# A change to a kernel

A Trainium2 kernel in raw Bass. Each change is traced through the code before it is run; then its result is given, and at the end why.

## The kernel

This version passes the check below.

~~~python
from contextlib import ExitStack
import concourse.bass as bass
from concourse import mybir
F32 = mybir.dt.float32
F32R = mybir.dt.float32r
I32 = mybir.dt.int32
U32 = mybir.dt.uint32
ALU = mybir.AluOpType
ACT = mybir.ActivationFunctionType
P = 128
N_TABLES = 26
N_FEATURES = N_TABLES + 1
PAD = 32
QUARTERS = 4
JQ = P // QUARTERS
GATHER_GROUP = 4
ONE_HOT_TABLES = [0, 10, 11, 16, 18, 23]
GATHERED_TABLES = [n for n in range(N_TABLES) if n not in ONE_HOT_TABLES]
N_ONE_HOT = len(ONE_HOT_TABLES)
N_GATHERED = len(GATHERED_TABLES)
SLOTS = [0] + [n + 1 for n in ONE_HOT_TABLES] + [n + 1 for n in GATHERED_TABLES]
LANES = 4
BLOCKS = -(-N_FEATURES // LANES)
BLOCK_ROWS = [min(LANES * c + LANES - 1, N_FEATURES - 1) for c in range(BLOCKS)]
BLOCK_AT = [sum(BLOCK_ROWS[:c]) for c in range(BLOCKS)]
PAIR_ROWS = sum(BLOCK_ROWS)
def dlrm_tower(nc, dense, ids_gather, ids_one_hot, tables, w_dense, w_pairs, b1, w2, b2, w3, out):
    batch = dense.shape[0]
    tiles = batch // P
    rows = tables[ONE_HOT_TABLES[0]].shape[0]
    KR = 125
    chunks = rows // KR
    hidden1 = w_dense.shape[2]
    hidden2 = w2.shape[1]
    n1, n2 = hidden1 // P, hidden2 // P
    assert all(tables[n].shape[0] == rows for n in ONE_HOT_TABLES) and rows == KR * chunks
    moved = 1 + N_GATHERED
    groups = [range(a, min(a + GATHER_GROUP, moved)) for a in range(0, moved, GATHER_GROUP)]
    NG = len(groups)
    act_groups = len(range(0, NG, 2))
    dve_groups = NG - act_groups
    assert NG == N_ONE_HOT
    HALF = JQ // 2
    def slot(m):
        return 0 if m == 0 else N_ONE_HOT + m
    with ExitStack() as ctx:
        def sb(name, shape, dt=F32):
            return ctx.enter_context(nc.sbuf_tensor(name, shape, dt))
        def psum(name, shape):
            return ctx.enter_context(nc.psum_tensor(name, shape, F32))
        def sem(name):
            return ctx.enter_context(nc.semaphore(name))
        ident = sb("ident", [P, P])
        row_id = sb("row_id", [KR, chunks])
        idx = sb("idx", [P, tiles, N_GATHERED], I32)
        ids_all = sb("ids_all", [KR, N_ONE_HOT, batch], I32)
        table = sb("table", [KR, N_ONE_HOT, chunks, P])
        table_hi = [sb(f"table_hi{i}", [KR, chunks, P], F32R) for i in range(2)]
        table_lo = [sb(f"table_lo{i}", [KR, chunks, P], F32R) for i in range(2)]
        one_hot = [sb(f"one_hot{i}", [KR, chunks, batch], F32R) for i in range(2)]
        looked_up = sb("looked_up", [P, N_ONE_HOT, batch])
        e = sb("e", [P, moved, P])
        eT = sb("eT", [P, P, PAD])
        gram = sb("gram", [P, LANES * BLOCKS, JQ])
        pairs_t = sb("pairs_t", [P, QUARTERS, PAIR_ROWS])
        pairs = sb("pairs", [PAIR_ROWS, LANES, P])
        wd = sb("wd", [P, 2, hidden1])
        wd_sum = sb("wd_sum", [P, hidden1])
        wp = sb("wp", [PAIR_ROWS, LANES, hidden1])
        w2s = sb("w2s", [P, n1, hidden2])
        w3s = sb("w3s", [P, n2])
        b1s = sb("b1s", [P, n1])
        b2s = sb("b2s", [P, n2])
        h1 = sb("h1", [P, n1, P])
        h2 = sb("h2", [P, n2, P])
        y = sb("y", [1, batch])
        ps_x = [psum(f"ps_x{i}", [P, GATHER_GROUP, P]) for i in range(2)]
        ps_g = [psum(f"ps_g{i}", [P, 512]) for i in range(2)]
        ps_t = [psum(f"ps_t{i}", [P, 4, P]) for i in range(2)]
        ps_h = [psum(f"ps_h{i}", [P, n1 // 2, P]) for i in range(2)]
        ps_z = [ps_g[i][:, 0:2 * P].rearrange("p (q s) -> p q s", q=2) for i in range(2)]
        ps_h2 = [ps_t[i][:, 0, :] for i in range(n2)]
        ps_y = ps_g[1][0:1, 0:P]
        s_idx = sem("s_idx")
        s_ids_all = [sem(f"s_ids_all{i}") for i in range(N_ONE_HOT)]
        s_table = [sem(f"s_table{i}") for i in range(N_ONE_HOT)]
        s_dense = sem("s_dense")
        s_wd = sem("s_wd")
        s_w = sem("s_w")
        s_wd_sum = sem("s_wd_sum")
        s_eT_read = sem("s_eT_read")
        s_gathered = [sem(f"s_gathered{i}") for i in range(NG)]
        s_const = sem("s_const")
        s_hi = sem("s_hi")
        s_lo = sem("s_lo")
        s_one_hot = sem("s_one_hot")
        s_lookup = sem("s_lookup")
        s_looked_up = sem("s_looked_up")
        s_zero = sem("s_zero")
        s_moved = sem("s_moved")
        s_x_act = sem("s_x_act")
        s_x_dve = sem("s_x_dve")
        s_slots = sem("s_slots")
        s_gram = sem("s_gram")
        s_gram_act = sem("s_gram_act")
        s_gram_dve = sem("s_gram_dve")
        s_turn = sem("s_turn")
        s_turn_act = sem("s_turn_act")
        s_turn_dve = sem("s_turn_dve")
        s_pairs = sem("s_pairs")
        s_pairs_act = sem("s_pairs_act")
        s_pairs_dve = sem("s_pairs_dve")
        s_h1 = sem("s_h1")
        s_h1_act = sem("s_h1_act")
        s_h1_dve = sem("s_h1_dve")
        s_h2 = sem("s_h2")
        s_h2_act = sem("s_h2_act")
        s_h2_dve = sem("s_h2_dve")
        s_y = sem("s_y")
        s_y_row = sem("s_y_row")
        s_out = sem("s_out")
        block = ctx.enter_context(nc.Block())
        @block.sync
        def _(sp):
            for i, n in enumerate(ONE_HOT_TABLES):
                sp.dma_start(ids_all[:, i, :], ids_one_hot[i].partition_broadcast(KR)).then_inc(s_ids_all[i], 16)
                sp.dma_start(table[:, i], tables[n].rearrange("(p c) d -> p c d", c=chunks)).then_inc(s_table[i], 16)
            sp.dma_start(wd[:], w_dense.rearrange("s p n -> p s n")).then_inc(s_wd, 16)
            sp.dma_start(wp[:], w_pairs.rearrange("a p n -> p a n")).then_inc(s_w, 16)
            sp.dma_start(w2s[:], w2.rearrange("(c p) n -> p c n", p=P)).then_inc(s_w, 16)
            sp.dma_start(w3s[:], w3).then_inc(s_w, 16)
            sp.dma_start(b1s[:], b1).then_inc(s_w, 16)
            sp.dma_start(b2s[:], b2).then_inc(s_w, 16)
            for t in range(1, tiles):
                sp.wait_ge(s_moved, NG * (t - 1) + 1)
                sp.dma_start(e[:, 0, :], dense[t * P:(t + 1) * P, :]).then_inc(s_dense, 16)
            sp.wait_ge(s_y_row, tiles)
            sp.dma_start(out.rearrange("b o -> o b"), y[:]).then_inc(s_out, 16)
            sp.wait_ge(s_out, 16)
        @block.gpsimd
        def _(pool):
            pool.memset(ident[:], 0.0).then_inc(s_const, 1)
            pool.iota(row_id[:], [[1, chunks]], base=0, channel_multiplier=chunks,
                      allow_small_or_imprecise_dtypes=True).then_inc(s_const, 1)
            pool.wait_ge(s_const, 1)
            pool.affine_select(out=ident[:], in_=ident[:], compare_op=ALU.not_equal, fill=1.0, base=0,
                               pattern=[[-1, P]], channel_multiplier=1).then_inc(s_const, 1)
            pool.wait_ge(s_idx, 16)
            for t in range(tiles):
                for g, group in enumerate(groups):
                    if t:
                        pool.wait_ge(s_moved, NG * (t - 1) + g + 1)
                    for m in group:
                        if m:
                            pool.indirect_dma_start(
                                e[:, m, :], None, tables[GATHERED_TABLES[m - 1]],
                                bass.IndirectOffsetOnAxis(ap=idx[:, t, m - 1:m].bitcast(U32), axis=0),
                            ).then_inc(s_gathered[g], 16)
        @block.scalar
        def _(act):
            def to_eT(g):
                group = groups[g]
                parts = [(0, 0, 1), (slot(1), 1, len(group))] if g == 0 else [(slot(group[0]), 0, len(group))]
                for at, a, b in parts:
                    last = act.copy(eT[:, :, at:at + b - a].rearrange("p s f -> p f s"), ps_x[0][:, a:b, :])
                last.then_inc(s_x_act, 1)
            def tile(t, more):
                act.wait_ge(s_gram, 2 * t + 1)
                act.copy(gram[:, 0:N_FEATURES, 0:HALF].rearrange("p g j -> p j g"),
                         ps_g[0][:, 0:HALF * N_FEATURES].rearrange("p (j g) -> p j g", g=N_FEATURES)).then_inc(s_gram_act, 1)
                act.wait_ge(s_turn, 2 * t + 1)
                for c in range(4):
                    last = act.copy(pairs_t[:, :, BLOCK_AT[c]:BLOCK_AT[c] + BLOCK_ROWS[c]],
                                    ps_t[0][:, c, :].rearrange("p (q f) -> p q f", f=PAD)[:, :, 0:BLOCK_ROWS[c]])
                last.then_inc(s_turn_act, 1)
                act.wait_ge(s_pairs, t + 1)
                act.copy(pairs[:, :, 0:2 * JQ].rearrange("p a (q j) -> p q a j", j=JQ),
                         ps_z[0][0:PAIR_ROWS].rearrange("p q (a j) -> p q a j", j=JQ)).then_inc(s_pairs_act, 1)
                if more:
                    act.wait_ge(s_eT_read, t + 1)
                    act.wait_ge(s_moved, NG * (t + 1) + 1)
                    to_eT(0)
                act.wait_ge(s_h1, 2 * t + 1)
                for n in range(n1 // 2):
                    act.activation(h1[:, n, :], ps_h[0][:, n, :], ACT.Relu, bias=b1s[:, n:n + 1]).then_inc(s_h1_act, 1)
                for n in range(0, n2, 2):
                    act.wait_ge(s_h2, n2 * t + n + 1)
                    act.activation(h2[:, n, :], ps_h2[n], ACT.Relu, bias=b2s[:, n:n + 1]).then_inc(s_h2_act, 1)
                if more:
                    for g in range(2, NG, 2):
                        act.wait_ge(s_moved, NG * (t + 1) + g + 1)
                        to_eT(g)
            act.dma_start(idx[:], ids_gather.rearrange("t p f -> p t f")).then_inc(s_idx, 16)
            act.dma_start(e[:, 0, :], dense[0:P, :]).then_inc(s_dense, 16)
            for n in range(N_ONE_HOT):
                act.wait_ge(s_table[n], 16)
                if n >= 2:
                    act.wait_ge(s_lookup, n - 1)
                act.activation(table_hi[n % 2][:], table[:, n], ACT.Copy).then_inc(s_hi, 1)
                if n:
                    act.wait_ge(s_lookup, n)
                    act.copy(looked_up[:, n - 1, :], ps_g[(n - 1) % 2][:]).then_inc(s_looked_up, 1)
                if n % 2:
                    act.wait_ge(s_moved, n)
                    to_eT(n - 1)
            act.wait_ge(s_lookup, N_ONE_HOT)
            act.copy(looked_up[:, N_ONE_HOT - 1, :], ps_g[(N_ONE_HOT - 1) % 2][:]).then_inc(s_looked_up, 1)
            act.wait_ge(s_w, 16 * 5)
            with act.Fori(0, tiles - 1) as t:
                tile(t, True)
            tile(tiles - 1, False)
        @block.vector
        def _(dve):
            def to_eT(g):
                group = groups[g]
                at = slot(group[0])
                dve.tensor_copy(eT[:, :, at:at + len(group)].rearrange("p s f -> p f s"),
                                ps_x[1][:, 0:len(group), :]).then_inc(s_x_dve, 1)
            def one_hot_slots(t):
                dve.tensor_copy(eT[:, :, 1:1 + N_ONE_HOT].rearrange("p s f -> p f s"),
                                looked_up[:, :, bass.ts(t, P)]).then_inc(s_slots, 1)
            def tile(t, more):
                dve.wait_ge(s_gram, 2 * t + 2)
                dve.tensor_copy(gram[:, 0:N_FEATURES, HALF:JQ].rearrange("p g j -> p j g"),
                                ps_g[1][:, 0:HALF * N_FEATURES].rearrange("p (j g) -> p j g", g=N_FEATURES)).then_inc(s_gram_dve, 1)
                dve.wait_ge(s_turn, 2 * t + 2)
                for c in range(4, BLOCKS):
                    last = dve.tensor_copy(pairs_t[:, :, BLOCK_AT[c]:BLOCK_AT[c] + BLOCK_ROWS[c]],
                                           ps_t[1][:, c - 4, :].rearrange("p (q f) -> p q f", f=PAD)[:, :, 0:BLOCK_ROWS[c]])
                last.then_inc(s_turn_dve, 1)
                dve.wait_ge(s_pairs, t + 1)
                dve.tensor_copy(pairs[:, :, 2 * JQ:4 * JQ].rearrange("p a (q j) -> p q a j", j=JQ),
                                ps_z[1][0:PAIR_ROWS].rearrange("p q (a j) -> p q a j", j=JQ)).then_inc(s_pairs_dve, 1)
                if more:
                    dve.wait_ge(s_eT_read, t + 1)
                    one_hot_slots(t + 1)
                    dve.wait_ge(s_moved, NG * (t + 1) + 2)
                    to_eT(1)
                dve.wait_ge(s_h1, 2 * t + 2)
                for n in range(n1 // 2, n1):
                    dve.tensor_scalar(h1[:, n, :], ps_h[1][:, n - n1 // 2, :], b1s[:, n:n + 1], 0.0, ALU.add, ALU.max).then_inc(s_h1_dve, 1)
                for n in range(1, n2, 2):
                    dve.wait_ge(s_h2, n2 * t + n + 1)
                    dve.tensor_scalar(h2[:, n, :], ps_h2[n], b2s[:, n:n + 1], 0.0, ALU.add, ALU.max).then_inc(s_h2_dve, 1)
                dve.wait_ge(s_y, t + 1)
                dve.tensor_copy(y[0:1, bass.ts(t, P)], ps_y).then_inc(s_y_row, 1)
                if more:
                    for g in range(3, NG, 2):
                        dve.wait_ge(s_moved, NG * (t + 1) + g + 1)
                        to_eT(g)
            dve.memset(eT[:, :, N_FEATURES:PAD], 0.0).then_inc(s_zero, 1)
            dve.memset(gram[:, N_FEATURES:LANES * BLOCKS, :], 0.0).then_inc(s_zero, 1)
            dve.wait_ge(s_const, 2)
            for n in range(N_ONE_HOT):
                dve.wait_ge(s_ids_all[n], 16)
                if n >= 2:
                    dve.wait_ge(s_lookup, n - 1)
                for c in range(chunks):
                    last = dve.tensor_scalar(one_hot[n % 2][:, c, :], ids_all[:, n, :], row_id[:, c:c + 1], None,
                                             ALU.is_equal)
                last.then_inc(s_one_hot, 1)
                dve.wait_ge(s_hi, n + 1)
                dve.tensor_tensor(table_lo[n % 2][:], table[:, n], table_hi[n % 2][:].bitcast(F32),
                                  ALU.subtract).then_inc(s_lo, 1)
                if n and n % 2 == 0:
                    dve.wait_ge(s_moved, n)
                    to_eT(n - 1)
            dve.wait_ge(s_wd, 16)
            dve.tensor_tensor(wd_sum[:], wd[:, 0, :], wd[:, 1, :], ALU.add).then_inc(s_wd_sum, 1)
            dve.wait_ge(s_moved, NG)
            to_eT(NG - 1)
            dve.wait_ge(s_looked_up, N_ONE_HOT)
            one_hot_slots(0)
            dve.wait_ge(s_w, 16 * 5)
            with dve.Fori(0, tiles - 1) as t:
                tile(t, True)
            tile(tiles - 1, False)
        @block.tensor
        def _(pe):
            def move(t, g):
                if g == 0:
                    pe.wait_ge(s_dense, 16 * t + 16)
                pe.wait_ge(s_gathered[g], 16 * len([m for m in groups[g] if m]) * (t + 1))
                for i, m in enumerate(groups[g]):
                    last = pe.transpose(ps_x[g % 2][:, i, :], e[:, m, :], ident[:])
                last.then_inc(s_moved, 1)
            def move_next(t, g):
                if g % 2 == 0:
                    pe.wait_ge(s_x_act, act_groups * (t + 1) + g // 2)
                else:
                    pe.wait_ge(s_x_dve, dve_groups * (t + 1) + g // 2)
                move(t + 1, g)
            def tile(t, more):
                pe.wait_ge(s_x_act, act_groups * (t + 1))
                pe.wait_ge(s_x_dve, dve_groups * (t + 1))
                pe.wait_ge(s_slots, t + 1)
                for j in range(JQ):
                    at = (j % HALF) * N_FEATURES
                    for q in range(QUARTERS):
                        s = q * JQ + j
                        last = pe.matmul(ps_g[j // HALF][q * PAD:(q + 1) * PAD, at:at + N_FEATURES], eT[:, s, :],
                                         eT[:, s, 0:N_FEATURES], start=True, stop=True, tile_position=(0, q * PAD))
                    if j % HALF == HALF - 1:
                        last.then_inc(s_gram, 1)
                for n in range(n1):
                    last = pe.matmul(ps_h[n // 2][:, n % 2, :], wd_sum[:, n * P:(n + 1) * P], eT[:, :, 0],
                              start=(n % 2 == 0), stop=False, skip_group_check=True)
                last.then_inc(s_eT_read, 1)
                pe.wait_ge(s_gram_act, t + 1)
                pe.wait_ge(s_gram_dve, t + 1)
                for c in range(BLOCKS):
                    last = pe.transpose(ps_t[c // 4][:, c % 4, :],
                                        gram[:, LANES * c:LANES * c + LANES, :].rearrange("p g j -> p (g j)"), ident[:])
                    if c in (3, BLOCKS - 1):
                        last.then_inc(s_turn, 1)
                if more:
                    move_next(t, 0)
                pe.wait_ge(s_turn_act, t + 1)
                pe.wait_ge(s_turn_dve, t + 1)
                for q in range(QUARTERS):
                    last = pe.transpose(ps_z[q // 2][0:PAIR_ROWS, q % 2, :], pairs_t[:, q, :], ident[:])
                last.then_inc(s_pairs, 1)
                if more:
                    move_next(t, 1)
                pe.wait_ge(s_pairs_act, t + 1)
                pe.wait_ge(s_pairs_dve, t + 1)
                for n in range(n1):
                    for a in range(LANES):
                        last = pe.matmul(ps_h[n // 2][:, n % 2, :], wp[:, a, n * P:(n + 1) * P], pairs[:, a, :],
                                         start=False, stop=(a == LANES - 1), skip_group_check=True)
                    if n % 2:
                        last.then_inc(s_h1, 1)
                for n in range(n2):
                    for k in range(n1):
                        if n == 0 and k < n1 // 2:
                            pe.wait_ge(s_h1_act, (n1 // 2) * t + k + 1)
                        elif n == 0:
                            pe.wait_ge(s_h1_dve, (n1 // 2) * t + k - n1 // 2 + 1)
                        last = pe.matmul(ps_h2[n], w2s[:, k, n * P:(n + 1) * P], h1[:, k, :],
                                         start=(k == 0), stop=(k == n1 - 1))
                    last.then_inc(s_h2, 1)
                pe.wait_ge(s_h2_act, t + 1)
                pe.wait_ge(s_h2_dve, t + 1)
                for n in range(n2):
                    last = pe.matmul(ps_y, w3s[:, n:n + 1], h2[:, n, :], start=(n == 0), stop=(n == n2 - 1))
                last.then_inc(s_y, 1)
                if more:
                    for g in range(2, NG):
                        move_next(t, g)
                    pe.wait_ge(s_y_row, t + 1)
            pe.wait_ge(s_const, 3)
            for n in range(N_ONE_HOT):
                pe.wait_ge(s_one_hot, n + 1)
                pe.wait_ge(s_lo, n + 1)
                if n >= 2:
                    pe.wait_ge(s_looked_up, n - 1)
                for i, half in enumerate((table_hi, table_lo)):
                    for c in range(chunks):
                        last = pe.matmul(ps_g[n % 2][:], half[n % 2][:, c, :], one_hot[n % 2][:, c, :],
                                         start=(i == 0 and c == 0), stop=(i == 1 and c == chunks - 1))
                last.then_inc(s_lookup, 1)
                if n >= 2:
                    pe.wait_ge(s_x_act if n % 2 == 0 else s_x_dve, n // 2)
                move(0, n)
            pe.wait_ge(s_looked_up, N_ONE_HOT)
            pe.wait_ge(s_wd_sum, 1)
            pe.wait_ge(s_w, 16 * 5)
            pe.wait_ge(s_zero, 2)
            with pe.Fori(0, tiles - 1) as t:
                tile(t, True)
            tile(tiles - 1, False)
def kernel(**inputs):
    import numpy as np
    import concourse.bacc as bacc
    from concourse.bass_utils import run_bass_kernel_spmd
    nc = bacc.Bacc("TRN2", target_bir_lowering=False, num_devices=1)
    given = {name: np.asarray(a) for name, a in inputs.items()}
    batch = given["ids"].shape[0]
    w1 = given["W_top1"]
    zero_row = w1.shape[0]
    row_of, at = {}, P
    for i in range(N_FEATURES):
        for j in range(i + 1, N_FEATURES):
            row_of[i, j] = at
            at += 1
    order = np.full((LANES, PAIR_ROWS), zero_row)
    for a in range(LANES):
        for c in range(BLOCKS):
            g = LANES * c + a
            for f in range(min(g, N_FEATURES - 1) if g < N_FEATURES else 0):
                order[a, BLOCK_AT[c] + f] = row_of[min(SLOTS[f], SLOTS[g]), max(SLOTS[f], SLOTS[g])]
    w1_padded = np.concatenate([w1, np.zeros((1, w1.shape[1]), w1.dtype)])
    arrays = {
        "dense": given["r_dense_features"],
        "ids_gather": given["ids"][:, GATHERED_TABLES].reshape(batch // P, P, N_GATHERED),
        "ids_one_hot": given["ids"].T[ONE_HOT_TABLES],
        "w_dense": np.stack([w1[:P], w1[-P:]]),
        "w_pairs": w1_padded[order],
        "b1": given["b_top1"].reshape(-1, P).T,
        "w2": given["W_top2"],
        "b2": given["b_top2"].reshape(-1, P).T,
        "w3": given["W_top3"].reshape(-1, P).T,
    }
    arrays.update({f"tbl_{n}": given[f"tbl_{n}"] for n in range(N_TABLES)})
    arrays = {name: np.ascontiguousarray(a) for name, a in arrays.items()}
    ap = {name: nc.dram_tensor(name, a.shape, mybir.dt.from_np(a.dtype), kind="ExternalInput").ap()
          for name, a in arrays.items()}
    out = nc.dram_tensor("y_out", (batch, 1), F32, kind="ExternalOutput").ap()
    dlrm_tower(nc, ap["dense"], ap["ids_gather"], ap["ids_one_hot"], [ap[f"tbl_{n}"] for n in range(N_TABLES)],
               ap["w_dense"], ap["w_pairs"], ap["b1"], ap["w2"], ap["b2"], ap["w3"], out)
    r = run_bass_kernel_spmd(nc, [arrays], core_ids=[0])
    return r.results[0]["y_out"]
~~~

## The check

Each version is built for the chip and then run in the instruction-level simulator with its race detector on. The run must end, and the outputs must be finite and agree with the reference within bounds. A version can fail by a data race, a semaphore race, a deadlock, NaN or inf, wrong values, a read of memory that it has not written, or a refusal by the build. The simulator fills memory that was never written with NaN and refuses most reads of bytes that still belong to an earlier tile.

## Change 1, to the kernel above

~~~diff
--- before.py
+++ after.py
@@ -37,9 +37,37 @@
     moved = 1 + N_GATHERED
     groups = [range(a, min(a + GATHER_GROUP, moved)) for a in range(0, moved, GATHER_GROUP)]
     NG = len(groups)
-    act_groups = len(range(0, NG, 2))
-    dve_groups = NG - act_groups
-    assert NG == N_ONE_HOT
+    SPAN = 2 * P
+    units = [(n, h) for h in range(batch // SPAN) for n in range(N_ONE_HOT)]
+    OH_RING = 4
+    FIRST_JOBS = [("look", 0), ("move", 0), ("look", 1), ("look", 2), ("move", 1), ("look", 3), ("move", 2),
+                  ("look", 4), ("look", 5), ("move", 3), ("look", 6), ("look", 7), ("move", 4), ("move", 5)]
+    FIRST_TILE_JOBS = [[("look", 8)], [("move", 0)], [("move", 1)], [("look", 9)],
+                       [("move", 2), ("look", 10), ("move", 3), ("look", 11), ("move", 4), ("move", 5)]]
+    TILE_JOBS = [[], [("move", 0)], [("move", 1)], [], [("move", 2), ("move", 3), ("move", 4), ("move", 5)]]
+    FIRST_LOOKS = sum(kind == "look" for kind, _ in FIRST_JOBS)
+    LAST_LOOK = FIRST_JOBS.index(("look", N_ONE_HOT - 1)) + 1
+    N_FIRST = len(FIRST_JOBS)
+    N_FIRST_TILE = sum(map(len, FIRST_TILE_JOBS))
+    N_TILE = sum(map(len, TILE_JOBS))
+    assert N_FIRST % 2 == 0 and N_FIRST_TILE % 2 == 0 and N_TILE % 2 == 0
+    def rounds_before(t):
+        if isinstance(t, int) and t == 0:
+            return N_FIRST // 2
+        return N_TILE // 2 * t + (N_FIRST + N_FIRST_TILE - N_TILE) // 2
+    def numbered(rounds, jobs, at=0):
+        return [(2 * rounds + at + i, rounds + (at + i) // 2, (at + i) % 2, kind, what)
+                for i, (kind, what) in enumerate(jobs)]
+    def jobs_at(t, point):
+        lists = FIRST_TILE_JOBS if isinstance(t, int) and t == 0 else TILE_JOBS
+        return numbered(rounds_before(t), lists[point], sum(map(len, lists[:point])))
+    first_jobs = numbered(0, FIRST_JOBS)
+    def move_job(t, g):
+        jobs = first_jobs if t == 0 else [j for point in range(5) for j in jobs_at(t - 1, point)]
+        return next(k for k, _, _, kind, what in jobs if (kind, what) == ("move", g))
+    def look_job(u):
+        jobs = first_jobs + [j for point in range(5) for j in jobs_at(0, point)]
+        return next(k for k, _, _, kind, what in jobs if (kind, what) == ("look", u))
     HALF = JQ // 2
     def slot(m):
         return 0 if m == 0 else N_ONE_HOT + m
@@ -55,9 +83,9 @@
         idx = sb("idx", [P, tiles, N_GATHERED], I32)
         ids_all = sb("ids_all", [KR, N_ONE_HOT, batch], I32)
         table = sb("table", [KR, N_ONE_HOT, chunks, P])
-        table_hi = [sb(f"table_hi{i}", [KR, chunks, P], F32R) for i in range(2)]
-        table_lo = [sb(f"table_lo{i}", [KR, chunks, P], F32R) for i in range(2)]
-        one_hot = [sb(f"one_hot{i}", [KR, chunks, batch], F32R) for i in range(2)]
+        table_hi = [sb(f"table_hi{n}", [KR, chunks, P], F32R) for n in range(N_ONE_HOT)]
+        table_lo = [sb(f"table_lo{n}", [KR, chunks, P], F32R) for n in range(N_ONE_HOT)]
+        one_hot = [sb(f"one_hot{i}", [KR, chunks, SPAN], F32R) for i in range(OH_RING)]
         looked_up = sb("looked_up", [P, N_ONE_HOT, batch])
         e = sb("e", [P, moved, P])
         eT = sb("eT", [P, P, PAD])
@@ -94,10 +122,8 @@
         s_hi = sem("s_hi")
         s_lo = sem("s_lo")
         s_one_hot = sem("s_one_hot")
-        s_lookup = sem("s_lookup")
-        s_looked_up = sem("s_looked_up")
         s_zero = sem("s_zero")
-        s_moved = sem("s_moved")
+        s_x = sem("s_x")
         s_x_act = sem("s_x_act")
         s_x_dve = sem("s_x_dve")
         s_slots = sem("s_slots")
@@ -119,6 +145,13 @@
         s_y = sem("s_y")
         s_y_row = sem("s_y_row")
         s_out = sem("s_out")
+        def copies(kind, what, bank):
+            if kind == "look":
+                n, h = units[what]
+                return [(looked_up[:, n, h * SPAN:(h + 1) * SPAN], bank[:, 0:2, :].rearrange("p a s -> p (a s)"))]
+            group = groups[what]
+            parts = [(0, 0, 1), (slot(1), 1, len(group))] if what == 0 else [(slot(group[0]), 0, len(group))]
+            return [(eT[:, :, at:at + b - a].rearrange("p s f -> p f s"), bank[:, a:b, :]) for at, a, b in parts]
         block = ctx.enter_context(nc.Block())
         @block.sync
         def _(sp):
@@ -132,7 +165,7 @@
             sp.dma_start(b1s[:], b1).then_inc(s_w, 16)
             sp.dma_start(b2s[:], b2).then_inc(s_w, 16)
             for t in range(1, tiles):
-                sp.wait_ge(s_moved, NG * (t - 1) + 1)
+                sp.wait_ge(s_x, move_job(t - 1, 0) + 1)
                 sp.dma_start(e[:, 0, :], dense[t * P:(t + 1) * P, :]).then_inc(s_dense, 16)
             sp.wait_ge(s_y_row, tiles)
             sp.dma_start(out.rearrange("b o -> o b"), y[:]).then_inc(s_out, 16)
@@ -149,7 +182,7 @@
             for t in range(tiles):
                 for g, group in enumerate(groups):
                     if t:
-                        pool.wait_ge(s_moved, NG * (t - 1) + g + 1)
+                        pool.wait_ge(s_x, move_job(t - 1, g) + 1)
                     for m in group:
                         if m:
                             pool.indirect_dma_start(
@@ -158,16 +191,18 @@
                             ).then_inc(s_gathered[g], 16)
         @block.scalar
         def _(act):
-            def to_eT(g):
-                group = groups[g]
-                parts = [(0, 0, 1), (slot(1), 1, len(group))] if g == 0 else [(slot(group[0]), 0, len(group))]
-                for at, a, b in parts:
-                    last = act.copy(eT[:, :, at:at + b - a].rearrange("p s f -> p f s"), ps_x[0][:, a:b, :])
-                last.then_inc(s_x_act, 1)
+            def empty(jobs):
+                for k, _, bank, kind, what in jobs:
+                    if bank == 0:
+                        act.wait_ge(s_x, k + 1)
+                        for out, in_ in copies(kind, what, ps_x[0]):
+                            last = act.copy(out, in_)
+                        last.then_inc(s_x_act, 1)
             def tile(t, more):
                 act.wait_ge(s_gram, 2 * t + 1)
                 act.copy(gram[:, 0:N_FEATURES, 0:HALF].rearrange("p g j -> p j g"),
                          ps_g[0][:, 0:HALF * N_FEATURES].rearrange("p (j g) -> p j g", g=N_FEATURES)).then_inc(s_gram_act, 1)
+                empty(jobs_at(t, 0) if more else [])
                 act.wait_ge(s_turn, 2 * t + 1)
                 for c in range(4):
                     last = act.copy(pairs_t[:, :, BLOCK_AT[c]:BLOCK_AT[c] + BLOCK_ROWS[c]],
@@ -178,44 +213,46 @@
                          ps_z[0][0:PAIR_ROWS].rearrange("p q (a j) -> p q a j", j=JQ)).then_inc(s_pairs_act, 1)
                 if more:
                     act.wait_ge(s_eT_read, t + 1)
-                    act.wait_ge(s_moved, NG * (t + 1) + 1)
-                    to_eT(0)
+                    empty(jobs_at(t, 1) + jobs_at(t, 2))
                 act.wait_ge(s_h1, 2 * t + 1)
                 for n in range(n1 // 2):
                     act.activation(h1[:, n, :], ps_h[0][:, n, :], ACT.Relu, bias=b1s[:, n:n + 1]).then_inc(s_h1_act, 1)
+                if more:
+                    empty(jobs_at(t, 3))
                 for n in range(0, n2, 2):
                     act.wait_ge(s_h2, n2 * t + n + 1)
                     act.activation(h2[:, n, :], ps_h2[n], ACT.Relu, bias=b2s[:, n:n + 1]).then_inc(s_h2_act, 1)
                 if more:
-                    for g in range(2, NG, 2):
-                        act.wait_ge(s_moved, NG * (t + 1) + g + 1)
-                        to_eT(g)
+                    empty(jobs_at(t, 4))
             act.dma_start(idx[:], ids_gather.rearrange("t p f -> p t f")).then_inc(s_idx, 16)
             act.dma_start(e[:, 0, :], dense[0:P, :]).then_inc(s_dense, 16)
             for n in range(N_ONE_HOT):
                 act.wait_ge(s_table[n], 16)
-                if n >= 2:
-                    act.wait_ge(s_lookup, n - 1)
-                act.activation(table_hi[n % 2][:], table[:, n], ACT.Copy).then_inc(s_hi, 1)
-                if n:
-                    act.wait_ge(s_lookup, n)
-                    act.copy(looked_up[:, n - 1, :], ps_g[(n - 1) % 2][:]).then_inc(s_looked_up, 1)
-                if n % 2:
-                    act.wait_ge(s_moved, n)
-                    to_eT(n - 1)
-            act.wait_ge(s_lookup, N_ONE_HOT)
-            act.copy(looked_up[:, N_ONE_HOT - 1, :], ps_g[(N_ONE_HOT - 1) % 2][:]).then_inc(s_looked_up, 1)
+                act.activation(table_hi[n][:], table[:, n], ACT.Copy).then_inc(s_hi, 1)
+                empty(first_jobs[2 * n:2 * n + 2])
+            empty(first_jobs[2 * N_ONE_HOT:])
             act.wait_ge(s_w, 16 * 5)
-            with act.Fori(0, tiles - 1) as t:
+            tile(0, True)
+            with act.Fori(1, tiles - 1) as t:
                 tile(t, True)
             tile(tiles - 1, False)
         @block.vector
         def _(dve):
-            def to_eT(g):
-                group = groups[g]
-                at = slot(group[0])
-                dve.tensor_copy(eT[:, :, at:at + len(group)].rearrange("p s f -> p f s"),
-                                ps_x[1][:, 0:len(group), :]).then_inc(s_x_dve, 1)
+            def empty(jobs):
+                for k, _, bank, kind, what in jobs:
+                    if bank == 1:
+                        dve.wait_ge(s_x, k + 1)
+                        for out, in_ in copies(kind, what, ps_x[1]):
+                            last = dve.tensor_copy(out, in_)
+                        last.then_inc(s_x_dve, 1)
+            def one_hot_rows(u):
+                n, h = units[u]
+                if u >= OH_RING:
+                    dve.wait_ge(s_x, look_job(u - OH_RING) + 1)
+                for c in range(chunks):
+                    last = dve.tensor_scalar(one_hot[u % OH_RING][:, c, :], ids_all[:, n, h * SPAN:(h + 1) * SPAN],
+                                             row_id[:, c:c + 1], None, ALU.is_equal)
+                last.then_inc(s_one_hot, 1)
             def one_hot_slots(t):
                 dve.tensor_copy(eT[:, :, 1:1 + N_ONE_HOT].rearrange("p s f -> p f s"),
                                 looked_up[:, :, bass.ts(t, P)]).then_inc(s_slots, 1)
@@ -223,6 +260,7 @@
                 dve.wait_ge(s_gram, 2 * t + 2)
                 dve.tensor_copy(gram[:, 0:N_FEATURES, HALF:JQ].rearrange("p g j -> p j g"),
                                 ps_g[1][:, 0:HALF * N_FEATURES].rearrange("p (j g) -> p j g", g=N_FEATURES)).then_inc(s_gram_dve, 1)
+                empty(jobs_at(t, 0) if more else [])
                 dve.wait_ge(s_turn, 2 * t + 2)
                 for c in range(4, BLOCKS):
                     last = dve.tensor_copy(pairs_t[:, :, BLOCK_AT[c]:BLOCK_AT[c] + BLOCK_ROWS[c]],
@@ -233,66 +271,76 @@
                                 ps_z[1][0:PAIR_ROWS].rearrange("p q (a j) -> p q a j", j=JQ)).then_inc(s_pairs_dve, 1)
                 if more:
                     dve.wait_ge(s_eT_read, t + 1)
-                    one_hot_slots(t + 1)
-                    dve.wait_ge(s_moved, NG * (t + 1) + 2)
-                    to_eT(1)
+                    empty(jobs_at(t, 1) + jobs_at(t, 2))
+                if isinstance(t, int) and t == 0:
+                    one_hot_rows(FIRST_LOOKS + 2)
                 dve.wait_ge(s_h1, 2 * t + 2)
                 for n in range(n1 // 2, n1):
                     dve.tensor_scalar(h1[:, n, :], ps_h[1][:, n - n1 // 2, :], b1s[:, n:n + 1], 0.0, ALU.add, ALU.max).then_inc(s_h1_dve, 1)
+                if more:
+                    empty(jobs_at(t, 3))
                 for n in range(1, n2, 2):
                     dve.wait_ge(s_h2, n2 * t + n + 1)
                     dve.tensor_scalar(h2[:, n, :], ps_h2[n], b2s[:, n:n + 1], 0.0, ALU.add, ALU.max).then_inc(s_h2_dve, 1)
                 dve.wait_ge(s_y, t + 1)
                 dve.tensor_copy(y[0:1, bass.ts(t, P)], ps_y).then_inc(s_y_row, 1)
-                if more:
-                    for g in range(3, NG, 2):
-                        dve.wait_ge(s_moved, NG * (t + 1) + g + 1)
-                        to_eT(g)
+                if isinstance(t, int) and t == 0:
+                    one_hot_rows(FIRST_LOOKS + 3)
+                if more:
+                    one_hot_slots(t + 1)
+                    empty(jobs_at(t, 4))
             dve.memset(eT[:, :, N_FEATURES:PAD], 0.0).then_inc(s_zero, 1)
             dve.memset(gram[:, N_FEATURES:LANES * BLOCKS, :], 0.0).then_inc(s_zero, 1)
             dve.wait_ge(s_const, 2)
             for n in range(N_ONE_HOT):
                 dve.wait_ge(s_ids_all[n], 16)
-                if n >= 2:
-                    dve.wait_ge(s_lookup, n - 1)
-                for c in range(chunks):
-                    last = dve.tensor_scalar(one_hot[n % 2][:, c, :], ids_all[:, n, :], row_id[:, c:c + 1], None,
-                                             ALU.is_equal)
-                last.then_inc(s_one_hot, 1)
+                one_hot_rows(n)
                 dve.wait_ge(s_hi, n + 1)
-                dve.tensor_tensor(table_lo[n % 2][:], table[:, n], table_hi[n % 2][:].bitcast(F32),
+                dve.tensor_tensor(table_lo[n][:], table[:, n], table_hi[n][:].bitcast(F32),
                                   ALU.subtract).then_inc(s_lo, 1)
-                if n and n % 2 == 0:
-                    dve.wait_ge(s_moved, n)
-                    to_eT(n - 1)
+                empty(first_jobs[2 * n - 2:2 * n] if n else [])
+            one_hot_rows(N_ONE_HOT)
+            empty(first_jobs[2 * N_ONE_HOT - 2:2 * N_ONE_HOT])
+            one_hot_rows(N_ONE_HOT + 1)
             dve.wait_ge(s_wd, 16)
             dve.tensor_tensor(wd_sum[:], wd[:, 0, :], wd[:, 1, :], ALU.add).then_inc(s_wd_sum, 1)
-            dve.wait_ge(s_moved, NG)
-            to_eT(NG - 1)
-            dve.wait_ge(s_looked_up, N_ONE_HOT)
+            dve.wait_ge(s_x_act, sum(bank == 0 for _, _, bank, _, _ in first_jobs[:LAST_LOOK]))
+            dve.wait_ge(s_x_dve, sum(bank == 1 for _, _, bank, _, _ in first_jobs[:LAST_LOOK]))
             one_hot_slots(0)
+            empty(first_jobs[2 * N_ONE_HOT:])
+            one_hot_rows(FIRST_LOOKS)
+            one_hot_rows(FIRST_LOOKS + 1)
             dve.wait_ge(s_w, 16 * 5)
-            with dve.Fori(0, tiles - 1) as t:
+            tile(0, True)
+            with dve.Fori(1, tiles - 1) as t:
                 tile(t, True)
             tile(tiles - 1, False)
         @block.tensor
         def _(pe):
-            def move(t, g):
-                if g == 0:
-                    pe.wait_ge(s_dense, 16 * t + 16)
-                pe.wait_ge(s_gathered[g], 16 * len([m for m in groups[g] if m]) * (t + 1))
-                for i, m in enumerate(groups[g]):
-                    last = pe.transpose(ps_x[g % 2][:, i, :], e[:, m, :], ident[:])
-                last.then_inc(s_moved, 1)
-            def move_next(t, g):
-                if g % 2 == 0:
-                    pe.wait_ge(s_x_act, act_groups * (t + 1) + g // 2)
-                else:
-                    pe.wait_ge(s_x_dve, dve_groups * (t + 1) + g // 2)
-                move(t + 1, g)
+            def run(jobs, t):
+                for k, emptied, bank, kind, what in jobs:
+                    if not (isinstance(k, int) and k < 2):
+                        pe.wait_ge((s_x_act, s_x_dve)[bank], emptied)
+                    if kind == "look":
+                        n, _ = units[what]
+                        pe.wait_ge(s_one_hot, what + 1)
+                        pe.wait_ge(s_lo, min(what + 1, N_ONE_HOT))
+                        for half in (table_hi, table_lo):
+                            for c in range(chunks):
+                                last = pe.matmul(ps_x[bank][:, 0:2, :].rearrange("p a s -> p (a s)"), half[n][:, c, :],
+                                                 one_hot[what % OH_RING][:, c, :],
+                                                 start=(half is table_hi and c == 0),
+                                                 stop=(half is table_lo and c == chunks - 1))
+                    else:
+                        if what == 0:
+                            pe.wait_ge(s_dense, 16 * t + 16)
+                        pe.wait_ge(s_gathered[what], 16 * len([m for m in groups[what] if m]) * (t + 1))
+                        for i, m in enumerate(groups[what]):
+                            last = pe.transpose(ps_x[bank][:, i, :], e[:, m, :], ident[:])
+                    last.then_inc(s_x, 1)
             def tile(t, more):
-                pe.wait_ge(s_x_act, act_groups * (t + 1))
-                pe.wait_ge(s_x_dve, dve_groups * (t + 1))
+                pe.wait_ge(s_x_act, rounds_before(t))
+                pe.wait_ge(s_x_dve, rounds_before(t))
                 pe.wait_ge(s_slots, t + 1)
                 for j in range(JQ):
                     at = (j % HALF) * N_FEATURES
@@ -306,6 +354,8 @@
                     last = pe.matmul(ps_h[n // 2][:, n % 2, :], wd_sum[:, n * P:(n + 1) * P], eT[:, :, 0],
                               start=(n % 2 == 0), stop=False, skip_group_check=True)
                 last.then_inc(s_eT_read, 1)
+                if more:
+                    run(jobs_at(t, 0), t + 1)
                 pe.wait_ge(s_gram_act, t + 1)
                 pe.wait_ge(s_gram_dve, t + 1)
                 for c in range(BLOCKS):
@@ -314,14 +364,14 @@
                     if c in (3, BLOCKS - 1):
                         last.then_inc(s_turn, 1)
                 if more:
-                    move_next(t, 0)
+                    run(jobs_at(t, 1), t + 1)
                 pe.wait_ge(s_turn_act, t + 1)
                 pe.wait_ge(s_turn_dve, t + 1)
                 for q in range(QUARTERS):
                     last = pe.transpose(ps_z[q // 2][0:PAIR_ROWS, q % 2, :], pairs_t[:, q, :], ident[:])
                 last.then_inc(s_pairs, 1)
                 if more:
-                    move_next(t, 1)
+                    run(jobs_at(t, 2), t + 1)
                 pe.wait_ge(s_pairs_act, t + 1)
                 pe.wait_ge(s_pairs_dve, t + 1)
                 for n in range(n1):
@@ -330,6 +380,8 @@
                                          start=False, stop=(a == LANES - 1), skip_group_check=True)
                     if n % 2:
                         last.then_inc(s_h1, 1)
+                if more:
+                    run(jobs_at(t, 3), t + 1)
                 for n in range(n2):
                     for k in range(n1):
                         if n == 0 and k < n1 // 2:
@@ -345,28 +397,15 @@
                     last = pe.matmul(ps_y, w3s[:, n:n + 1], h2[:, n, :], start=(n == 0), stop=(n == n2 - 1))
                 last.then_inc(s_y, 1)
                 if more:
-                    for g in range(2, NG):
-                        move_next(t, g)
+                    run(jobs_at(t, 4), t + 1)
                     pe.wait_ge(s_y_row, t + 1)
             pe.wait_ge(s_const, 3)
-            for n in range(N_ONE_HOT):
-                pe.wait_ge(s_one_hot, n + 1)
-                pe.wait_ge(s_lo, n + 1)
-                if n >= 2:
-                    pe.wait_ge(s_looked_up, n - 1)
-                for i, half in enumerate((table_hi, table_lo)):
-                    for c in range(chunks):
-                        last = pe.matmul(ps_g[n % 2][:], half[n % 2][:, c, :], one_hot[n % 2][:, c, :],
-                                         start=(i == 0 and c == 0), stop=(i == 1 and c == chunks - 1))
-                last.then_inc(s_lookup, 1)
-                if n >= 2:
-                    pe.wait_ge(s_x_act if n % 2 == 0 else s_x_dve, n // 2)
-                move(0, n)
-            pe.wait_ge(s_looked_up, N_ONE_HOT)
+            run(first_jobs, 0)
             pe.wait_ge(s_wd_sum, 1)
             pe.wait_ge(s_w, 16 * 5)
             pe.wait_ge(s_zero, 2)
-            with pe.Fori(0, tiles - 1) as t:
+            tile(0, True)
+            with pe.Fori(1, tiles - 1) as t:
                 tile(t, True)
             tile(tiles - 1, False)
 def kernel(**inputs):
~~~

### Trace

**Step 1. The diff, in order.**
- Constants: `SPAN` 256, `units`, `OH_RING` 4, job lists, and helpers numbering jobs by bank and round.
- SBUF: `table_hi`/`table_lo` become six buffers each, and `one_hot` becomes four buffers of `SPAN` columns.
- Semaphores: `s_lookup`, `s_looked_up` and `s_moved` go, and `s_x` counts every job on `ps_x`.
- `copies`: destination and source for emptying one job.
- sync and gpsimd: `e` refill waits move to `s_x`.
- scalar: `empty` handles bank 0 (`ps_x[0]`). The prologue interleaves hi casts with `empty(first_jobs[2n:2n+2])`, and tile 0 is peeled.
- vector: `empty` handles bank 1, `one_hot_rows` fills the ring, and `one_hot_slots` moves to after `y`.
- tensor: `run` executes jobs. Lookups move from `ps_g` to `ps_x`, and some run inside tile 0.

**Step 2. Numbers.** The old lookup wrote `ps_g[...][:]` (512 columns) from `batch` columns, so batch is 512, tiles is 4, and `units` has 12 entries. `N_FIRST` is 14, `N_FIRST_TILE` is 1+1+1+1+6 = 10, and `N_TILE` is 6. `rounds_before(0)` = 7, and `rounds_before(t)` = 3t + 9, giving 12 at t = 1, which equals 7 + 5. The first tile index using the general formula joins correctly. All three parity asserts hold.

**Step 3. Space.** With `chunks` near 8 (rows is not printed), hi and lo grow from 4 to 12 buffers of 4096 bytes, adding 32 KiB. The one-hot total stays at 32 KiB. The whole comes near 186 KiB against about 208 KiB usable. The row count rests on an unseen input, but nothing suggests a refusal. PSUM keeps its eight banks.

**Step 4. New operands.** A lookup now writes `ps_x[bank][:, 0:2, :]`, 256 fp32 columns in one bank. Its moving operand is 256 columns of F32R, as before but narrower. The copies read PSUM on ScalarE and VectorE and write SBUF in F32, which both may do.

**Step 5. Bank reuse.** Does job k wait for the preceding job on its bank? `emptied` is k // 2, the number of earlier jobs on that bank. Job 2 waits for `s_x_act` ≥ 1, and job 14 waits for `s_x_act` ≥ 7, the seven even jobs 0 to 12. Only the first two jobs skip the wait. Each side increments once per job through `last.then_inc`. The arithmetic is consistent.

**Step 6. Ring reuse.** `one_hot_rows(4)` overwrites buffer 0 and waits for `look_job(0) + 1` = 1. `one_hot_rows(5)` waits for job 2, so `s_x` ≥ 3. Rows 8 wait for look 4 (job 7, `s_x` ≥ 8), and rows 11 wait for look 7 (job 11, `s_x` ≥ 12). No buffer is overwritten under a running lookup.

**Step 7. First jobs by index.** 0 look 0, 1 move 0, 2 look 1, 3 look 2, 4 move 1, 5 look 3, 6 move 2, 7 look 4, 8 look 5, 9 move 3, 10 look 6, 11 look 7, 12 move 4, 13 move 5. Even indices are emptied by scalar and odd ones by vector. Look `what` waits for `s_lo` ≥ `min(what + 1, 6)`, and vector makes `table_lo[n]` only after `dve.wait_ge(s_hi, n + 1)`.

**Step 8. Prologue run by hand.** Can scalar wait for a job that still needs a cast scalar has not issued?
- n = 0: scalar issues hi 0 (`s_hi` 1), then waits for `s_x` ≥ 1. Look 0 needs `s_lo` 1, which vector supplies. It closes.
- n = 1: scalar issues hi 1, then waits for job 2 (look 1), needing `s_lo` 2 and so `s_hi` 2. Vector does lo 1 before emptying job 1. It closes.
- n = 2: scalar issues hi 2, then waits for job 4. Job 3 ahead of it is look 2, needing `s_lo` 3 and `s_hi` 3. It closes.
- n = 3: scalar issues hi 3, then waits for job 6. Job 5 ahead is look 3, needing `s_lo` 4. It closes.
- n = 4: scalar issues hi 4, bringing `s_hi` to 5. `empty(first_jobs[8:10])` takes job 8 on bank 0 and waits for `s_x` ≥ 9.

Job 8 is look 5. In `run`, tensor executes `pe.wait_ge(s_lo, min(what + 1, N_ONE_HOT))`, which is `s_lo` ≥ 6.

**Step 9. The vector side there.** Vector at n = 4 issues rows 4 and lo 4 (`s_lo` 5), then empties job 7 − 0: `first_jobs[6:8]`, whose odd member is job 7, look 4, which needs only `s_lo` 5 and can run. At n = 5 it issues rows 5 (`s_x` ≥ 3, met) and reaches `dve.wait_ge(s_hi, 6)`. The sixth `s_hi` increment comes from `act.activation(table_hi[5][:], ...)` in scalar's n = 5 iteration, behind its blocked wait for `s_x` ≥ 9.

**Step 10. The cycle.** Scalar waits for job 8 on tensor, tensor waits for `s_lo` 6 on vector, and vector waits for `s_hi` 6 on scalar. `s_x` stands at 8, `s_lo` at 5, `s_hi` at 5. Could another increment open it? `s_hi` has a single source in that loop, `s_lo` a single source in vector, and `s_x` is incremented only by `run`, in program order. The removed code waited only for lookup n at iteration n, after its hi cast, so this dependency is new. The Trainium skill describes the ScalarE queue as strict FIFO, so the later cast cannot pass the blocked copy.

**Step 11. Remaining places.** In tile 0, looks 8 and 9 have rows made before the tile, rows 10 come before point 4, and rows 11 come after the `s_y` wait that tensor has already signalled. `one_hot_slots(0)` waits for 5 scalar and 4 vector jobs, covering looks 0 to 5. `one_hot_slots(2)` runs after `s_gram` of tile 1, which follows `s_x_act` and `s_x_dve` ≥ 12. These would hold if they were reached.

**Step 12. Weighing.** No race or unwritten read appears before job 8, and the operands are legal. The three-engine cycle does not depend on timing and occurs on every schedule in the prologue. The forecast is a deadlock, with scalar at `s_x` ≥ 9, vector at `s_hi` ≥ 6 and tensor at `s_lo` ≥ 6.

Verdict before the run: it deadlocks (chance of passing: 2 in 100).

### Result

The version deadlocked.

~~~text
DeadlockException: Deadlock detected!
simulate(): machine quiescent with 53 timeline(s) still parked — deadlock:
  core 0 I-186: parked on SemWait { wait: SyncWait { sync_type: semaphore, id: 129, ant_name: Some("s_x"), wait_mode: sem_ge_imm, wait_value: Some(10), wait_reg: None }, receive_overhead_ns: 8 }
  core 0 I-369: parked on SemWait { wait: SyncWait { sync_type: semaphore, id: 129, ant_name: Some("s_x"), wait_mode: sem_ge_imm, wait_value: Some(9), wait_reg: None }, receive_overhead_ns: 8 }
  core 0 I-544: parked on SemWait { wait: SyncWait { sync_type: semaphore, id: 125, ant_name: Some("s_hi"), wait_mode: sem_ge_imm, wait_value: Some(6), wait_reg: None }, receive_overhead_ns: 7 }
[cut]
~~~

## Trying a fix

Step 10 found it: `s_x` 9 is scalar's wait, `s_hi` 6 vector's; `s_x` 10 is gpsimd's, behind move 3. The list is cut before tensor. Scalar must cast before emptying. Vector repeats the slip: it empties look 7 before `one_hot_rows(N_ONE_HOT + 1)`; that is swapped.

~~~diff
--- before.py
+++ after.py
@@ -230,6 +230,6 @@
                 act.wait_ge(s_table[n], 16)
                 act.activation(table_hi[n][:], table[:, n], ACT.Copy).then_inc(s_hi, 1)
-                empty(first_jobs[2 * n:2 * n + 2])
-            empty(first_jobs[2 * N_ONE_HOT:])
+                empty(first_jobs[2 * n - 2:2 * n] if n else [])
+            empty(first_jobs[2 * N_ONE_HOT - 2:])
             act.wait_ge(s_w, 16 * 5)
             tile(0, True)
@@ -301,6 +301,6 @@
                 empty(first_jobs[2 * n - 2:2 * n] if n else [])
             one_hot_rows(N_ONE_HOT)
+            one_hot_rows(N_ONE_HOT + 1)
             empty(first_jobs[2 * N_ONE_HOT - 2:2 * N_ONE_HOT])
-            one_hot_rows(N_ONE_HOT + 1)
             dve.wait_ge(s_wd, 16)
             dve.tensor_tensor(wd_sum[:], wd[:, 0, :], wd[:, 1, :], ALU.add).then_inc(s_wd_sum, 1)
~~~

Scalar now issues its sixth cast before waiting for job 8, so `s_lo` 6 follows. Vector makes rows 7 after `s_x` reaches 6, then empties job 11, whose `s_one_hot` 8 now exists. Every job is still emptied once and in bank order, and no buffer is added. Tile 0's looks 8 to 11 also find their rows. The remaining risk is an unseen fault in the tiles, which the deadlock kept from running. Chance of passing: 90 in 100.

The patched version passed the check.

The run confirms that the two hunks together pass; neither ran alone, so neither is proven on its own, and the patched version was not run on a chip. The patch cures the fault. It gives up early emptying: scalar takes jobs 0, 2, 4, 6 and 8 one cast later, and vector takes job 11 after rows 7. The six-table buffers, the ring and the lookups in tile 0 stay. The try's place for tensor's park, among unprinted lines, is an inference from step 10.

## Why change 1 failed

The rule comes from the code: an engine must not wait for a job before issuing what that job, or one queued ahead of it, needs. Scalar's old loop kept it. Of tensor's work, before cast n it waited at most for `s_lookup` n − 1 and, for even n from 2, `s_moved` n − 1, and neither needs cast n. A chip would hang too: the skill page on hangs names an unsatisfiable set of semaphore waits as a cause.

The trace in hindsight. The forecast of a deadlock was right, and steps 8 to 10 decided it. Step 10 has one false statement: "The removed code waited only for lookup n at iteration n". It also waited for `s_lookup` n − 1 before the cast when n ≥ 2, and for `s_moved` n at odd n. Step 11 checks rows 8 to 11 but passes over rows 7, where vector waits for job 11 with `s_one_hot` at 7 of 8: by the code a second deadlock, which the patched version lacks. Step 3 rests on an unprinted row count ("near 8"); that the build reached the simulator settles that the space sufficed. The deadlock left step 11's claims about later code open; the patched version keeps those lines and passed with them.

To carry over. When a prologue is rewritten as a numbered job list shared by several engines, check for each engine's wait on job k that everything jobs 0 to k need from that engine, directly or through another engine, is already issued. After finding one cycle, continue past it, here to the rows for look 7.
